# A change to a kernel

A Trainium2 kernel in raw Bass. Each change is traced through the code before it is run; then its result is given, and at the end why.

## The inputs

From the reference program:

~~~python
kernel_name = 'mk_sandwich_d1_jaxref_r2_9c4913'
~~~

The reference program's inputs, by name, type and shape:

~~~text
L0_attn_x: float32 [4, 2048, 512]
L0_attn_Wq: float32 [512, 512]
L0_attn_Wk: float32 [512, 512]
L0_attn_Wv: float32 [512, 512]
L0_attn_Wg: float32 [512, 512]
L0_attn_Wb: float32 [512, 512]
L0_attn_Wa: float32 [16, 512]
L0_attn_dt_bias: float32 [16]
L0_attn_A_log: float32 [16]
L0_attn_norm_w: float32 [32]
L0_attn_Wo: float32 [512, 512]
L0_attn_bo: float32 [512]
L0_ffn_col_emb: float32 [16, 512]
L0_ffn_gate_w1: float32 [512, 256]
L0_ffn_gate_b1: float32 [256]
L0_ffn_gate_w2: float32 [256, 16]
L0_ffn_gate_b2: float32 [16]
L0_ffn_W_cols: float32 [16, 512, 128]
L0_ffn_b_cols: float32 [16, 128]
L0_ffn_proj_w: float32 [2048, 512]
L0_ffn_proj_b: float32 [512]
L0_ffn_ln_g: float32 [512]
L0_ffn_ln_b: float32 [512]
~~~

## The kernel

This version passes the check below. Parts that the changes do not touch are left out, as marked.

~~~python
import math
from contextlib import ExitStack
import concourse.bass as bass
from concourse import mybir
F32 = mybir.dt.float32
I32 = mybir.dt.int32
U32 = mybir.dt.uint32
ALU = mybir.AluOpType
ACT = mybir.ActivationFunctionType
AX = mybir.AxisListType
B, L, D = 4, 2048, 512
H, DH = 16, 32
P = 128
KD = D // P
HP = P // DH
T = 64
NT = L // T
BL = P // T
TB = B // BL
BT = B * T
C = DH
NC = T // C
CS = C // 2
G = KD * B
NP = 5
E, N = 16, 128
HID = 256
ROWS = B * L
XSW = D + 4
SHARE = ROWS + 2 * P
PADROW = E // 2 * SHARE
MQ = 4
NM = -(-(ROWS // P + E - 1) // MQ) * MQ
RSQRT_GUESS = float(0x5f3759df)
NEG = -1.0e30
WID = [CS - 1 - s for s in range(CS - 1)]
# ... lines 37 to 40 left out
GU = G // 2
NW = 3
TURNS = [("pair", 0, 1, i) for i in range(len(PACKS))] + [
    ("xT", 0), ("xT", 1), ("qk", 0), ("rms", 0), ("alpha",), ("qk", 1), ("rms", 1), ("ss", 0)] + [
    ("pair", 1, 0, i) for i in range(len(PACKS))] + [
    ("wo", 0), ("wo", 1), ("qk", 2), ("ss", 1), ("G", 0), ("G", 1), ("qk", 3)] + [
    ("pair", 1, 1, i) for i in range(len(PACKS))] + [
    ("ss", 2), ("gate", 0), ("ss", 3), ("gate", 1), ("beta", 0), ("xfT", 0), ("xfT", 1), ("beta", 1), ("hid",)] + [
    ("pair", 0, 0, i) for i in range(len(PACKS))] + [
    ("v", 0), ("logits",), ("v", 1), ("rank",)]
BANK = {use: n % NW for n, use in enumerate(TURNS)}
class Chain:
    def __init__(self, eng, sem):
        self.eng, self.sem, self.n = eng, sem, 0
    def __call__(self, ins, behind=0):
        self.n += 1
        ins.then_inc(self.sem, 1)
        self.eng.wait_ge(self.sem, self.n - behind)
    def restart(self):
        self.eng.sem_inc(self.sem, -self.n)
        self.n = 0
def sandwich_kernel(nc, x, w_in, wa, dt_bias, a_log, norm_w, wo, bo, col_emb, gw1, gb1, gw2, gb2,
                    w_cols, b_cols, proj_w, proj_b, ln_g, ln_b,
                    c_sq, c_sel, c_mask, c_iota, c_pad, c_tok, c_row, c_col, out, xs_dram):
    with ExitStack() as ctx:
        def sb(name, shape, dt=F32):
            return ctx.enter_context(nc.sbuf_tensor(name, shape, dt))
        def ps(name, shape):
            return ctx.enter_context(nc.psum_tensor(name, shape, F32))
        def sem(name):
            return ctx.enter_context(nc.semaphore(name))
        squares = sb("squares", [P, 5, P])
        ident, blk1, ucum, ustrict, ones = (squares[:, i, :] for i in range(5))
# ... lines 74 to 76 left out
        w_sb = sb("w_sb", [P, KD, NP * D])
        wa_sb = sb("wa_sb", [P, KD, H])
        dtb = sb("dtb", [P, H])
        neg_a = sb("neg_a", [P, H])
        nw = sb("nw", [P, 1])
        wo_sb = sb("wo_sb", [P, KD, D])
        bo_sb = sb("bo_sb", [P, D])
        gw1_sb = sb("gw1_sb", [P, KD, HID])
        gb1_sb = sb("gb1_sb", [P, HID // P])
        gw2_sb = sb("gw2_sb", [P, HID // P, E])
        gb2_sb = sb("gb2_sb", [P, E])
        ceT = sb("ceT", [P, KD, E])
# ... lines 89 to 94 stand in the diff
        stats = sb("stats", [P, TB, 6])
        mv = sb("mv", [P, TB, 2])
        ve = sb("ve", [P, TB])
        rstd = sb("rstd", [P, TB])
        nt1 = sb("nt1", [P, TB])
        nmr = sb("nmr", [P, TB])
        x_rstd = sb("x_rstd", [P, TB])
        x_nmr = sb("x_nmr", [P, TB])
        alog = sb("alog", [P, 4, TB * H])
        la = sb("la", [P, TB, H])
# ... lines 105 to 109 left out
        qr = [sb(f"qr{n}", [P, GU * T]) for n in range(2)]
# ... lines 111 to 115 left out
        A = [sb(f"A{c}", [P, G, 2, C]) for c in range(NC)]
# ... lines 117 to 126 left out
        y = sb("y", [P, TB, D])
        x1 = sb("x1", [P, TB, D])
# ... lines 129 to 135 left out
        slot = sb("slot", [P, TB], I32)
# ... lines 137 to 142 left out
        xfT = xn[:].rearrange("p b d -> p (b d)").rearrange("p (k t) -> p k t", k=KD)
# ... lines 144 to 152 left out
        def side_by_side(flat, at, n, width):
            return [flat[:, at + i * width:at + (i + 1) * width] for i in range(n)]
        wc = [a.rearrange("p (k n) -> p k n", k=KD) for a in side_by_side(w_flat, 0, MQ, D)]
        pw = side_by_side(w_flat, MQ * D, MQ, D)
        pb_sb, lg_sb, lb_sb = side_by_side(w_flat, 2 * MQ * D, 3, D)
        xs = side_by_side(w_flat, (2 * MQ + 3) * D, MQ, XSW)
        pad = w_flat[:, (2 * MQ + 3) * D + MQ * XSW:(2 * MQ + 3) * D + (MQ + 1) * XSW]
        xsb = [a[:, n * D:(n + 1) * D] for a in (vT_flat, beta_flat) for n in range(2)]
        ya = [a[:, n * D:(n + 1) * D] for a in (eg_flat, dec_flat) for n in range(2)]
        z = side_by_side(sel_flat, 0, MQ, D)
# ... lines 163 to 179 stand in the diff
        uq = ps("uq", [P, G, C])
        su = ps("su", [P, G, DH])
        kkq_flat = kkq[:].rearrange("p g a t -> p (g a t)")
        m_tp = [w[:] for w in work[0:2]]
        m_hp = [a[:].rearrange("p g t -> p (g t)")[:, 0:P] for a in (uk, uq)]
        m_yp = [kkq_flat[:, n * D:(n + 1) * D] for n in range(2)]
        loaded = sem("loaded")
        dve_step, act_step, pool_step = sem("dve_step"), sem("act_step"), sem("pool_step")
        names = """x_loaded xt_free xres_loaded x1_free x1_ready store_done
            x_norm_ready norm_ready xn_ready xT_full xT_ready alpha_full la_e_ready la_l_ready la_ready lax_ready
            G_full g_copied gT_ready diff_ready dec_ready eg_ready
            qk_full q_sq_ready ss_full q_r_ready qraw_free kq_free kq_ready_pe kq_ready_p
            v_full beta_full gate_full vb_ready beta_ready vb_free gate_ready sg_free
            pair_full pr_copied pr_ready pairs_free kkq_full kkq_free A_ready kt_ready kd_ready kqd_ready
            uk_full uq_free corr_full delT_ready S_ready S_ready_p su_full Sd_ready o_full
            o_sq_ready rms_full o_r_ready ctx_raw o_copied ctx_ready wo_full zn_ready y_ready
# ... lines 196 to 202 stand in the diff
        work_free = [sem(f"work{i}_free") for i in range(NW)]
        def bank(*use):
            return work[BANK[use]][:]
        def bank_free(*use):
            return work_free[BANK[use]]
        def unit(a, hp):
            return a[:, hp * GU:(hp + 1) * GU]
        def flat(a):
            return a.rearrange("p g t -> p (g t)")
        def per_chunk(a):
            return a.rearrange("p (g c t) -> p g c t", g=GU, c=NC)
        block = ctx.enter_context(nc.Block())
# ... lines 215 to 217 left out
        loads = [
            (squares[:], c_sq), (sel[:], c_sel), (mask[:], c_mask), (iota[:], c_iota), (tok0[:], c_tok), (krow[:], c_row), (col[:], c_col),
# ... lines 220 to 230 left out
        def _(sp):
            for dst, src in loads:
                sp.dma_start(dst, src).then_inc(loaded, 16)
            def load_tokens(i):
                sp.wait_ge(s["xt_free"], 1)
                sp.sem_inc(s["xt_free"], -1)
                for bl in range(BL):
                    sp.dma_start(xt[bl * T:(bl + 1) * T], x_v[bl, bass.ds(i, 1)].rearrange("i t b d -> (i t) b d"))\
                        .then_inc(s["x_loaded"], 16)
            def add_and_store(i):
                sp.wait_ge(s["x1_free"], 1)
                sp.sem_inc(s["x1_free"], -1)
                for bl in range(BL):
                    sp.dma_start(x1[bl * T:(bl + 1) * T], x_v[bl, bass.ds(i, 1)].rearrange("i t b d -> (i t) b d"))\
                        .then_inc(s["xres_loaded"], 16)
                sp.wait_ge(s["x1_ready"], 1)
                sp.sem_inc(s["x1_ready"], -1)
                for bl in range(BL):
                    sp.dma_start(out_v[bl, bass.ds(i, 1)].rearrange("i t b d -> (i t) b d"), x1[bl * T:(bl + 1) * T])\
                        .then_inc(s["store_done"], 16)
                sp.wait_ge(s["store_done"], 16 * BL)
                sp.sem_inc(s["store_done"], -(16 * BL))
            load_tokens(0)
            load_tokens(1)
            with sp.Fori(0, NT - 2) as i:
# ... lines 256 to 260 left out
            sp.wait_ge(s["table_ready"], 1)
            sp.sem_inc(s["table_ready"], -1)
            for dst, src in ((pad, c_pad), (pb_sb, proj_b.partition_broadcast(P)), (lg_sb, ln_g.partition_broadcast(P)),
                             (lb_sb, ln_b.partition_broadcast(P))):
                sp.dma_start(dst, src).then_inc(s["m_pad"], 16)
            sp.wait_ge(s["m_pad"], 64)
            sp.sem_inc(s["m_pad"], -64)
            for e in range(E):
                behind = nc.sync.value_load(cnt[0:1, e:e + 1], min_val=0, max_val=PADROW)
                sp.dma_start(xs_dram[bass.ds(behind, P)], pad).then_inc(s["m_pad"], 16)
            sp.dma_start(xs_dram[PADROW:PADROW + P], pad).then_inc(s["m_pad"], 16)
            sp.wait_ge(s["m_pad"], 16 * (E + 1))
            sp.sem_inc(s["m_pad"], -(16 * (E + 1)))
            sp.wait_ge(s["scat_done"], 16 * TB * NT)
            with sp.Fori(0, NM // MQ) as q:
                for u in range(MQ):
                    e_m = nc.sync.value_load(tab[0:1, 0, bass.ds(q * MQ + u, 1)], min_val=0, max_val=E - 1)
# ... lines 278 to 283 stand in the diff
                    sp.dma_start(wc[u], w_cols[bass.ds(e_m, 1)].rearrange("e (k p) n -> p (e k) n", p=P))\
                        .then_inc(m_wc[u], 16)
                    sp.dma_start(bc[:, u:u + 1], b_cols[bass.ds(e_m, 1)].rearrange("e n o -> (e n) o"))\
                        .then_inc(m_wc[u], 16)
                    sp.dma_start(pw[u], proj_w[bass.ds(e_m, 1)].rearrange("e n d -> (e n) d")).then_inc(m_wc[u], 16)
        @block.tensor
        def _(pe):
            def into(*use):
                pe.wait_ge(bank_free(*use), 1)
                pe.sem_inc(bank_free(*use), -1)
                return bank(*use)
            def project(name, j, hp, half):
# ... lines 296 to 298 left out
                for f in range(KD):
                    mm = pe.matmul(w[:, half * BT:(half + 1) * BT], w_sb[:, f, j * D + hg * P:j * D + (hg + 1) * P],
                                   xT[:, f, :], start=(f == 0), stop=(f == KD - 1))
                if half:
                    mm.then_inc(s[name + "_full"], 1)
# ... lines 304 to 308 left out
            def turn(name, src, n):
                w = into(name, n)
                for half in range(2):
                    f = 2 * n + half
                    for tb in range(TB):
                        mm = pe.transpose(w[:, half * BT + tb * P:half * BT + (tb + 1) * P], src[:, tb, f * P:(f + 1) * P], ident)
                mm.then_inc(s[name + "_full"], 1)
            def on_tiles(half, full, product):
                for g in range(half * GU, (half + 1) * GU):
                    for h in range(HP):
                        mm = product(g, slice(DH * h, DH * h + DH), slice(DH * h, DH * h + CS))
                if half and full:
                    mm.then_inc(s[full], 1)
# ... lines 322 to 327 left out
            def spread_pairs(c, j, i):
                w = into("pair", c, j, i)
                o = 0
                for t0 in PACKS[i]:
                    n = G * WID[t0]
                    mm = pe.matmul(w[:, o:o + n], sel[:, j * CS + t0, :], A[c][:, :, 0, j * CS + t0 + 1:(j + 1) * CS],
                                   start=(o == 0), stop=True, skip_group_check=True)
                    o += n
                mm.then_inc(s["pair_full"], 1)
# ... lines 337 to 368 left out
            def log_alpha(tb):
                w = bank("alpha") if tb else into("alpha")
                for f in range(KD):
                    mm = pe.matmul(w[:, tb * H:(tb + 1) * H], xT[:, f, tb * P:(tb + 1) * P], wa_sb[:, f, :],
                                   start=(f == 0), stop=(f == KD - 1))
                if tb == TB - 1:
                    mm.then_inc(s["alpha_full"], 1)
            def decays(hp):
                w = into("G", hp)
                for half in range(2):
                    hg = 2 * hp + half
                    for tb in range(TB):
                        mm = pe.matmul(w[:, half * BT + tb * P:half * BT + (tb + 1) * P],
                                       lax[:, tb, hg * HP:(hg + 1) * HP, :].rearrange("p h e -> p (h e)"), ucum,
                                       start=True, stop=True)
                mm.then_inc(s["G_full"], 1)
# ... lines 385 to 389 left out
            def output_projection(tb):
                w = into("wo", tb)
                for hg in range(KD):
                    mm = pe.matmul(w, flat(ctxT[:, hg * B + tb * BL:hg * B + (tb + 1) * BL, :]), wo_sb[:, hg, :],
                                   start=(hg == 0), stop=(hg == KD - 1))
                mm.then_inc(s["wo_full"], 1)
            def gate_hidden():
                w = into("hid")
                for n in range(HID // P):
                    for f in range(KD):
                        mm = pe.matmul(w[:, n * BT:(n + 1) * BT], gw1_sb[:, f, n * P:(n + 1) * P], xfT[:, f, :],
                                       start=(f == 0), stop=(f == KD - 1))
                mm.then_inc(s["hid_full"], 1)
            def gate_logits(tb):
# ... lines 404 to 407 left out
                tok = slice(tb * P, (tb + 1) * P)
                for f in range(KD):
                    pe.matmul(w[:, tb * 2 * E:tb * 2 * E + E], xfT[:, f, tok], ceT[:, f, :],
                              start=(f == 0), stop=(f == KD - 1))
                for n in range(HID // P):
                    mm = pe.matmul(w[:, tb * 2 * E + E:(tb + 1) * 2 * E], hT[:, n, tok], gw2_sb[:, n, :],
                                   start=(n == 0), stop=(n == HID // P - 1))
                if tb == TB - 1:
                    mm.then_inc(s["logits_full"], 1)
            def ranks():
# ... lines 418 to 425 left out
                for tb in range(TB):
                    mm = pe.matmul(w[:, TB * E:(TB + 1) * E], ones, oh[:, tb, :], start=False, stop=(tb == TB - 1),
                                   skip_group_check=True)
                mm.then_inc(s["rank_full"], 1)
# ... lines 430 to 574 left out
            pe.wait_ge(loaded, ALL)
            pe.wait_ge(s["ce_n"], 1)
            pe.sem_inc(s["ce_n"], -1)
            for k in range(KD):
                mm = pe.transpose(work[0][:, k * E:(k + 1) * E], ce[:, k * P:(k + 1) * P], ident[0:E, 0:E])
            mm.then_inc(s["ce_T"], 1)
            step(1, False, False, True)
            step(0, True, False, True)
            with pe.Fori(0, NT // 2 - 1):
                step(1, True, True, True)
                step(0, True, True, True)
# ... lines 586 to 619 stand in the diff
            def load_ln_exp():
                nc.scalar.preload_act_table_set("natural_log_exp_and_others")
            def norm_tokens(dst, src, r, nm, ready):
                for tb in range(TB):
                    link(nc.scalar.activation(dst[:, tb, 0:D], src[:, tb, :], ACT.Identity,
                                              scale=r[:, tb:tb + 1], bias=nm[:, tb:tb + 1]))
                    act.sem_inc(ready, 1)
            def copy_pairs(c, j):
                act.wait_ge(s["pairs_free"], 1)
                act.sem_inc(s["pairs_free"], -1)
                for i, pack in enumerate(PACKS):
# ... lines 631 to 633 left out
                    link(nc.scalar.activation(pairs[j][:, OFF[pack[0]]:OFF[pack[0]] + n], bank("pair", c, j, i)[:, 0:n], ACT.Copy))
                    act.sem_inc(bank_free("pair", c, j, i), 1)
                act.sem_inc(s["pr_copied"], 1)
            def copy_outputs(c):
                act.wait_ge(s["o_full"], 1)
                act.sem_inc(s["o_full"], -1)
                link(nc.scalar.activation(oT[:, :, c * C:(c + 1) * C], uq[:], ACT.Copy))
                act.sem_inc(s["uq_free"], 1)
            def copy_turned(name, dst, ready, n):
                act.wait_ge(s[name + "_full"], 1)
                act.sem_inc(s[name + "_full"], -1)
                link(nc.scalar.activation(dst[:, 2 * n:2 * n + 2, :].rearrange("p k t -> p (k t)"), bank(name, n), ACT.Copy))
                act.sem_inc(bank_free(name, n), 1)
                act.sem_inc(ready, 1)
            def copy_and_square(n):
# ... lines 649 to 652 left out
                link(nc.scalar.activation(qraw[n % 2][:], bank("qk", n), ACT.Copy))
# ... lines 654 to 656 left out
            def inverse_norm(n):
                r = qr[n % 2][:]
# ... lines 659 to 662 left out
                nc.scalar.activation(r, r, ACT.Exp, scale=-0.5, **({"bias": lnq[:]} if n < 2 else {}))\
                    .then_inc(s["q_r_ready"], 1)
            def copy_decays(hp, p_next):
# ... lines 666 to 668 left out
                link(nc.scalar.activation(gsb[hp], w, ACT.Copy))
# ... lines 670 to 681 left out
            def inverse_rms(hp):
                r = qr[hp][:]
                act.wait_ge(s["rms_full"], 1)
                act.sem_inc(s["rms_full"], -1)
                link(nc.scalar.activation(r, bank("rms", hp), ACT.Ln, scale=1.0 / DH, bias=eps6[:]))
# ... lines 687 to 692 left out
            def copy_values(hp):
                act.wait_ge(s["v_full"], 1)
                act.sem_inc(s["v_full"], -1)
                link(nc.scalar.activation(flat(unit(vT, hp)), bank("v", hp), ACT.Copy))
                act.sem_inc(bank_free("v", hp), 1)
            def step(p, chain, after, ahead):
# ... lines 699 to 716 left out
                if ahead:
# ... lines 718 to 720 left out
                    nc.scalar.activation(alog[:, 3, :], alog[:, 2, :], ACT.Ln, bias=1.0).then_inc(s["la_l_ready"], 1)
# ... lines 722 to 756 left out
                if after:
# ... lines 758 to 761 left out
                    for tb in range(TB):
                        link(nc.scalar.activation(junk[:, tb, :], xfw[:, tb, 0:D], ACT.Square, accum_out=ssq[:, tb:tb + 1]))
# ... lines 764 to 780 left out
                if after:
                    act.wait_ge(s["hid_full"], 1)
                    act.sem_inc(s["hid_full"], -1)
                    for n in range(HID // P):
                        link(nc.scalar.activation(hT[:, n, :], bank("hid")[:, n * BT:(n + 1) * BT], ACT.Gelu, bias=gb1_sb[:, n:n + 1]))
# ... lines 786 to 807 left out
            link(nc.scalar.activation(neg_a[:], neg_a[:], ACT.Exp))
            act.sem_inc(s["setup_a"], 1)
            link(nc.scalar.activation(junk[0:E, 0, :], ce, ACT.Square, accum_out=ce_s[:, 0:1]))
            act.sem_inc(s["ce_sq"], 1)
            link.restart()
            step(1, False, False, True)
            step(0, True, False, True)
            with act.Fori(0, NT // 2 - 1):
                step(1, True, True, True)
                step(0, True, True, True)
# ... lines 818 to 837 stand in the diff
            link = Chain(pool, pool_step)
            def decay_state(p, c):
                pool.wait_ge(s["S_ready_p"], 1)
                pool.sem_inc(s["S_ready_p"], -1)
                nc.gpsimd.tensor_tensor(Sd[:], S[:], eg_end[p][:, :, c:c + 1].to_broadcast([P, G, DH]), ALU.mult)\
                    .then_inc(s["Sd_ready"], 1)
            def decay_k_and_q(c):
                link(nc.gpsimd.tensor_tensor(kqd[c][:], kq[:, :, c], eg[:, :, c * C:(c + 1) * C].unsqueeze(2).to_broadcast([P, G, 2, C]),
                                             ALU.mult))
                pool.sem_inc(s["kqd_ready"], 1)
            def pairs_times_beta(c, j):
                pool.wait_ge(s["pr_copied"], 1)
                pool.sem_inc(s["pr_copied"], -1)
                for t0 in range(CS - 1):
                    a = pairs[j][:, OFF[t0]:OFF[t0] + G * WID[t0]].rearrange("p (g t) -> p g t", g=G)
                    t = c * C + j * CS + t0 + 1
                    ins = nc.gpsimd.tensor_tensor(a, a, beta[:, :, t:t + WID[t0]], ALU.mult)
                ins.then_inc(s["pr_ready"], 1)
            def step(p, chain, after, ahead, added):
                if chain:
# ... lines 858 to 863 left out
                    for c in range(NC):
                        link(nc.gpsimd.tensor_tensor(kd[c][:], kd[c][:], dec[:, :, c * C + C - 1:c * C + C].to_broadcast([P, G, C]),
                                                     ALU.mult))
                        pool.sem_inc(s["kd_ready"], 1)
                if ahead:
                    pool.wait_ge(s["la_ready"], 1)
                    pool.sem_inc(s["la_ready"], -1)
                    nc.gpsimd.tensor_copy(lax, la[:].unsqueeze(3).to_broadcast([P, TB, H, DH])).then_inc(s["lax_ready"], 1)
                if after:
                    for hp in range(2):
                        pool.wait_ge(s["o_copied"], 1)
                        pool.sem_inc(s["o_copied"], -1)
                        nc.gpsimd.tensor_tensor(unit(ctxT, hp), unit(ctxT, hp), unit(silu[1 - p], hp), ALU.mult)\
# ... lines 877 to 879 left out
                if after:
                    pool.wait_ge(s["xres_loaded"], 16 * BL)
                    pool.sem_inc(s["xres_loaded"], -(16 * BL))
                    for tb in range(TB):
                        pool.wait_ge(s["zn_ready"], 1)
                        pool.sem_inc(s["zn_ready"], -1)
                        link(nc.gpsimd.tensor_tensor(x1[:, tb, :], x1[:, tb, :], y[:, tb, :], ALU.add))
                    pool.sem_inc(s["y_ready"], 1)
                    pool.sem_inc(s["x1_ready"], 1)
                if ahead:
                    for hp in range(2):
# ... lines 891 to 893 left out
                        link(nc.gpsimd.tensor_tensor(d, gsb[hp], gT[hp], ALU.subtract))
                        dt = d.rearrange("p (n t) -> p n t", t=C)
                        link(nc.gpsimd.tensor_tensor(dt, dt, mask[:].unsqueeze(1).to_broadcast([P, GU * NC, C]), ALU.add))
# ... lines 897 to 906 left out
                    pool.wait_ge(s["beta_ready"], 2)
                    pool.sem_inc(s["beta_ready"], -2)
                    pairs_times_beta(0, 0)
                if after:
                    pool.wait_ge(s["slot_ready"], 1)
                    pool.sem_inc(s["slot_ready"], -1)
                    for tb in range(TB):
                        nc.gpsimd.indirect_dma_start(
                            xs_dram, bass.IndirectOffsetOnAxis(ap=slot[:, tb:tb + 1].bitcast(U32), axis=0),
                            xfw[:, tb, :], None).then_inc(s["scat_done"], 16)
# ... lines 917 to 922 stand in the diff
            pool.sem_inc(s["base_ready"], 1)
            for n in ("xt_free", "x1_free", "kkq_free", "uq_free", "sg_free", "S_ready_p"):
                pool.sem_inc(s[n], 1)
            for f in work_free:
                pool.sem_inc(f, 1)
            for n in ("pairs_free", "qraw_free"):
                pool.sem_inc(s[n], 2)
            link.restart()
            ROW = 16 * TB
            step(1, False, False, True, None)
            step(0, True, False, True, None)
            with pool.Fori(0, NT // 2 - 1) as i:
                step(1, True, True, True, i * (2 * ROW) + ROW)
                step(0, True, True, True, i * (2 * ROW) + 2 * ROW)
            step(1, True, True, False, (NT - 1) * ROW)
            step(0, False, True, False, NT * ROW)
# ... lines 939 to 968 stand in the diff
            link = Chain(dve, dve_step)
            v = nc.vector
            turns = (slice(0, G // 2), slice(G // 2, G))
            def rsqrt(r, var, t):
                link(v.tensor_scalar(r.bitcast(I32), var.bitcast(I32), -0.5, RSQRT_GUESS, ALU.mult, ALU.add))
                for _ in range(3):
                    link(v.tensor_tensor(t, r, r, ALU.mult))
                    link(v.scalar_tensor_tensor(t, t, -0.5, var, ALU.mult, ALU.mult))
                    link(v.scalar_tensor_tensor(r, t, 1.5, r, ALU.add, ALU.mult))
            def token_stats(src, tb):
                link(v.bn_stats(stats[:, tb, :], src[:, tb, :]))
                link(v.bn_aggr(mv[:, tb, :], stats[:, tb, :]))
            def token_norm(r, nm, ready):
                link(v.tensor_scalar(ve[:], mv[:, :, 1], 1e-5, None, ALU.add))
                rsqrt(r[:], ve[:], nt1[:])
                link(v.scalar_tensor_tensor(nm[:], mv[:, :, 0], -1.0, r[:], ALU.mult, ALU.mult))
# ... lines 985 to 991 left out
            def decay_products(c):
                dve.wait_ge(s["kkq_full"], 1)
                dve.sem_inc(s["kkq_full"], -1)
                link(v.tensor_tensor(A[c][:], kkq[:], dec[:, :, c * C:(c + 1) * C].unsqueeze(2).to_broadcast([P, G, 2, C]), ALU.mult))
                dve.sem_inc(s["kkq_free"], 1)
                dve.sem_inc(s["A_ready"], 1)
            def solve_half(c, j):
                h = slice(j * CS, (j + 1) * CS)
                th = slice(c * C + j * CS, c * C + (j + 1) * CS)
                for g in turns:
                    link(v.tensor_tensor(Ut[:, g], vT[:, g, th], uk[:, g, h], ALU.subtract), behind=1)
                for g in turns:
                    link(v.tensor_tensor(U[:, g, h], Ut[:, g], beta[:, g, th], ALU.mult), behind=1)
# ... lines 1005 to 1009 left out
                for t0 in range(CS - 1):
                    n, at = WID[t0], j * CS + t0
                    pr = pairs[j][:, OFF[t0]:OFF[t0] + G * n].rearrange("p (g t) -> p g t", g=G)
                    for g in turns:
                        link(v.tensor_tensor(Ut[:, g, 0:n], pr[:, g], U[:, g, at:at + 1].to_broadcast([P, G // 2, n]),
                                             ALU.mult), behind=1)
                    for g in turns:
                        link(v.tensor_tensor(U[:, g, at + 1:at + 1 + n], U[:, g, at + 1:at + 1 + n], Ut[:, g, 0:n],
                                             ALU.subtract), behind=1)
# ... lines 1019 to 1022 left out
            def add_to_state():
# ... lines 1024 to 1027 left out
                link(v.tensor_tensor(S[:], Sd[:], su[:], ALU.add))
                dve.sem_inc(s["S_ready"], 1)
                dve.sem_inc(s["S_ready_p"], 1)
            def scale(n):
# ... lines 1032 to 1034 left out
                link(v.tensor_tensor(unit(kq, hp)[:, :, :, 1 - j, :], per_chunk(qraw[n % 2][:]), per_chunk(qr[n % 2][:]), ALU.mult))
# ... lines 1036 to 1038 left out
            def alpha_argument():
                dve.wait_ge(s["alpha_full"], 1)
                dve.sem_inc(s["alpha_full"], -1)
                link(v.tensor_tensor(alog[:, 0, :].rearrange("p (b h) -> p b h", b=TB),
                                     bank("alpha")[:, 0:TB * H].rearrange("p (b h) -> p b h", b=TB),
                                     dtb[:].unsqueeze(1).to_broadcast([P, TB, H]), ALU.add))
                dve.sem_inc(bank_free("alpha"), 1)
                link(v.scalar_tensor_tensor(alog[:, 1, :], alog[:, 0, :], -1.0, alog[:, 0, :], ALU.mult, ALU.max))
                dve.sem_inc(s["la_e_ready"], 1)
            def log_alpha():
                dve.wait_ge(s["la_l_ready"], 1)
                dve.sem_inc(s["la_l_ready"], -1)
                link(v.scalar_tensor_tensor(alog[:, 1, :], alog[:, 0, :], 0.0, alog[:, 3, :], ALU.max, ALU.add))
                link(v.tensor_tensor(la[:], alog[:, 1, :].rearrange("p (b h) -> p b h", b=TB),
                                     neg_a[:].unsqueeze(1).to_broadcast([P, TB, H]), ALU.mult))
                dve.sem_inc(s["la_ready"], 1)
            def normed_outputs(hp):
                dve.wait_ge(s["o_r_ready"], 1)
                dve.sem_inc(s["o_r_ready"], -1)
                link(v.scalar_tensor_tensor(flat(unit(ctxT, hp)), flat(unit(oT, hp)), nw[:], qr[hp][:], ALU.mult, ALU.mult))
                dve.sem_inc(s["ctx_raw"], 1)
                dve.sem_inc(s["o_copied"], 1)
            def choose_columns():
# ... lines 1062 to 1064 left out
                link(v.tensor_tensor(lt[:, 1], lw[:, :, 1, :], gb2_sb[:].unsqueeze(1).to_broadcast([P, TB, E]), ALU.add))
                dve.sem_inc(s["lg_ready"], 1)
                link(v.tensor_tensor(lt[:, 0], lw[:, :, 0, :], rstd[:].unsqueeze(2).to_broadcast([P, TB, E]), ALU.mult))
# ... lines 1068 to 1070 left out
                link(v.tensor_scalar(lt[:, 1], lt[:, 1], 0.5, 0.5, ALU.mult, ALU.add))
                link(v.tensor_tensor(lt[:, 0], lt[:, 0], lt[:, 1], ALU.add))
                link(v.tensor_reduce(l1[:, 0, :], lt[:, 0], AX.X, ALU.max))
                link(v.tensor_tensor(lt[:, 2], lt[:, 0], l1[:, 0, :].unsqueeze(2).to_broadcast([P, TB, E]), ALU.subtract))
                dve.sem_inc(s["d_ready"], 1)
                link(v.tensor_scalar(lt[:, 4], lt[:, 2], 0.0, -float(E), ALU.is_ge, ALU.mult))
                link(v.tensor_tensor(lt[:, 4], lt[:, 4], iota[:].unsqueeze(1).to_broadcast([P, TB, E]), ALU.add))
                link(v.tensor_reduce(l1[:, 1, :], lt[:, 4], AX.X, ALU.min))
                link(v.tensor_tensor(oh[:], lt[:, 4], l1[:, 1, :].unsqueeze(2).to_broadcast([P, TB, E]), ALU.is_equal))
# ... lines 1080 to 1082 left out
                link(v.tensor_reduce(l1[:, 2, :], lt[:, 3], AX.X, ALU.add))
                link(v.reciprocal(xfw[:, :, D], l1[:, 2, :]))
                link(v.tensor_copy(xfw[:, :, D + 1], tokf[:]))
                link(v.tensor_scalar(tokf[:], tokf[:], float(T), None, ALU.add))
                link(v.memset(xfw[:, :, D + 2:XSW], 0.0))
            def rows_of_tokens():
# ... lines 1089 to 1091 left out
                link(v.tensor_tensor(lt[:, 5], w[:, 0:TB * E].rearrange("p (b e) -> p b e", b=TB),
                                     base[:].unsqueeze(1).to_broadcast([P, TB, E]), ALU.add))
                link(v.tensor_tensor(base[:], base[:], w[:, TB * E:(TB + 1) * E], ALU.add))
                dve.sem_inc(bank_free("rank"), 1)
                link(v.tensor_tensor(lt[:, 5], lt[:, 5], col[:, 1, :].unsqueeze(1).to_broadcast([P, TB, E]), ALU.mult))
                link(v.tensor_tensor(lt[:, 5], lt[:, 5], col[:, 0, :].unsqueeze(1).to_broadcast([P, TB, E]), ALU.add))
                link(v.tensor_tensor(lt[:, 5], lt[:, 5], oh[:], ALU.mult))
                link(v.tensor_reduce(slotf[:], lt[:, 5], AX.X, ALU.add))
                link(v.tensor_copy(slot[:], slotf[:]))
                dve.sem_inc(s["slot_ready"], 1)
            def step(p, chain, after, ahead):
# ... lines 1103 to 1128 left out
                if after:
                    for tb in range(TB):
                        dve.wait_ge(s["wo_full"], 1)
                        dve.sem_inc(s["wo_full"], -1)
                        link(v.tensor_tensor(y[:, tb, :], bank("wo", tb), bo_sb[:], ALU.add))
# ... lines 1134 to 1156 left out
                if ahead:
                    scale(2)
                    scale(3)
                    for hp in range(2):
                        dve.wait_ge(s["gate_ready"], 1)
                        dve.sem_inc(s["gate_ready"], -1)
                        link(v.tensor_tensor(flat(unit(silu[1 - p], hp)), bank("gate", hp), sg[:], ALU.mult))
# ... lines 1164 to 1174 left out
                if after:
# ... lines 1176 to 1178 left out
                    rsqrt(rstd[:], ve[:], nt1[:])
# ... lines 1180 to 1187 left out
            link(v.memset(lnq[:], -0.5 * math.log(DH)))
# ... lines 1189 to 1191 left out
            link(v.tensor_scalar(neg_a[:], neg_a[:], -1.0, None, ALU.mult))
# ... lines 1193 to 1195 left out
            rsqrt(ce_s[:, 2:3], ce_s[:, 1:2], ce_s[:, 3:4])
            link(v.tensor_scalar(ce, ce, ce_s[:, 2:3], None, ALU.mult))
# ... lines 1198 to 1200 left out
            link(v.tensor_copy(ceT[:].rearrange("p k e -> p (k e)"), work[0][:, 0:KD * E]))
            dve.wait_ge(s["base_ready"], 1)
            dve.sem_inc(s["base_ready"], -1)
            link(v.tensor_copy(tokf[:], tok0[:]))
            next_tokens_norm()
            link.restart()
            step(1, False, False, True)
            step(0, True, False, True)
            with dve.Fori(0, NT // 2 - 1):
                step(1, True, True, True)
                step(0, True, True, True)
# ... lines 1212 to 1218 stand in the diff
            link(v.tensor_reduce(tb[:, 0, :], tb2[:], AX.X, ALU.add))
            link(v.tensor_copy(tb[:, 1, :], tb[:, 0, :]))
            for e in range(1, E):
                link(v.tensor_tensor(tb[:, 1, e:e + 1], tb[:, 1, e:e + 1], tb[:, 1, e - 1:e], ALU.add))
            link(v.tensor_tensor(tb2[:], tb[:, 1, :].unsqueeze(2).to_broadcast([P, E, P]),
                                 krow[:].unsqueeze(1).to_broadcast([P, E, P]), ALU.is_le))
            link(v.tensor_reduce(tabf[:, 1, :], tb2[:].rearrange("p e m -> p m e"), AX.X, ALU.add))
            for n, step in ((2, tb[:, 0, :]), (3, col[:, 3, :]), (4, col[:, 4, :])):
                link(v.tensor_tensor(tb3[:], tb2[:], step.unsqueeze(2).to_broadcast([P, E, P]), ALU.mult))
                link(v.tensor_reduce(tabf[:, n, :], tb3[:].rearrange("p e m -> p m e"), AX.X, ALU.add))
            link(v.tensor_tensor(tabf[:, 2, :], krow[:], tabf[:, 2, :], ALU.subtract))
            link(v.tensor_scalar(tabf[:, 4, :], tabf[:, 4, :], 1.0, float(P), ALU.add, ALU.mult))
            link(v.tensor_tensor(tabf[:, 4, :], tabf[:, 4, :], tabf[:, 2, :], ALU.mult))
# ... lines 1232 to 1267 stand in the diff
    e = np.arange(E)
    front, sign = e // 2 * SHARE, 1 - 2 * (e % 2)
    first = np.where(e % 2, front + SHARE - 1, front)
    behind = np.where(e % 2, first + 1 - P, first)
    return np.stack([first, sign, behind, np.diff(behind, append=PADROW), np.diff(sign, append=0)])
def constants():
    import numpy as np
    p = np.arange(P)
    same = (p[:, None] // DH) == (p[None, :] // DH)
    squares = np.stack([np.eye(P), same, same & (p[:, None] <= p[None, :]), p[:, None] < p[None, :],
# ... lines 1278 to 1282 left out
    pad[:, D + 1] = 2 * ROWS
    tok = (np.arange(TB)[None, :] * BL + p[:, None] // T) * L + p[:, None] % T
    row = np.broadcast_to(p, (P, P))
    col = np.broadcast_to(column_rows(), (P, 5, E))
    return {n: np.ascontiguousarray(a, dtype=np.float32) for n, a in
            dict(c_sq=squares, c_sel=sel, c_mask=mask, c_iota=iota, c_pad=pad, c_tok=tok, c_row=row, c_col=col).items()}
def kernel(**inputs):
# ... lines 1290 to 1293 left out
    laid = {
# ... lines 1295 to 1299 left out
        "w_cols": a["ffn_W_cols"], "b_cols": a["ffn_b_cols"][:, :, None], "proj_w": a["ffn_proj_w"].reshape(E, N, D),
# ... lines 1301 to 1304 left out
    for name, v in laid.items():
        arrays[f"in_{name}"] = v = np.ascontiguousarray(v)
        args[name] = nc.dram_tensor(f"in_{name}", v.shape, mybir.dt.from_np(v.dtype), kind="ExternalInput").ap()
    out = nc.dram_tensor("out", (B, L, D), F32, kind="ExternalOutput").ap()
# ... lines 1309 to 1311 left out
~~~

## The check

Each version is built for the chip and then run in the instruction-level simulator with its race detector on. The run must end, and the outputs must be finite and agree with the reference within bounds. A version can fail by a data race, a semaphore race, a deadlock, NaN or inf, wrong values, a read of memory that it has not written, or a refusal by the build. The simulator fills memory that was never written with NaN and refuses most reads of bytes that still belong to an earlier tile. The race detector takes semaphore waits and drains, with what follows from them, as order. Queue order serves between TensorE's matmuls and transposes, except in the row-tile case below; on another engine it does not order a compute instruction's write after an earlier compute instruction's read, whatever the distance. It also counts as data races, when nothing orders them, two engines on one PSUM bank and 32-partition quadrant, reads included; two matmuls from different row tiles of one tiling mode into one bank and quadrant; and two Pool instructions in which different Q7 cores both read or both write the same 16 partitions, the cores being counted from each operand's start partition. A wait on an engine's compute instruction covers its earlier compute instructions. Most reads of SBUF or PSUM bytes last written under another tensor's name are refused, padding included.

## Change 1, to the kernel above

~~~diff
--- before.py
+++ after.py
@@ -89,6 +89,7 @@
         ce_s = sb("ce_s", [E, 4])
         eps6 = sb("eps6", [P, 1])
         lnq = sb("lnq", [P, 1])
+        minus_half = sb("minus_half", [P, 1])
         xt = sb("xt", [P, TB, D])
         xn = sb("xn", [P, TB, D])
         xT = sb("xT", [P, KD, BT])
@@ -163,17 +164,27 @@
         xsT = [a.rearrange("p (k t) -> p k t", k=KD) for a in side_by_side(kq_flat, 0, 2, D)]
         hm = side_by_side(kq_flat, 2 * D, 2, P)
         tb2, tb3 = (a.rearrange("p (e m) -> p e m", e=E) for a in side_by_side(sel_flat, 0, 2, E * P))
-        tb = sb("tb", [P, 10, E])
         krow = sb("krow", [P, P])
         col = sb("col", [P, 5, E])
-        tab = sb("tab", [P, 2, P], I32)
-        cnt = sb("cnt", [P, E], I32)
-        toki = sb("toki", [P, MQ], I32)
-        bc = sb("bc", [P, MQ])
-        mst = sb("mst", [P, 2, 6])
-        mmv = sb("mmv", [P, 2, 2])
-        ms = sb("ms", [P, 2, MQ, 2])
-        mt = sb("mt", [P, 3, 2])
+        at = 0
+        def in_qr(*shape, dt=F32):
+            nonlocal at
+            n = math.prod(shape)
+            a, at = qr[0][:, at:at + n], at + n
+            dims = {f"d{i}": d for i, d in enumerate(shape)}
+            names = " ".join(dims)
+            return a.bitcast(dt).rearrange(f"p ({names}) -> p {names}", **dims)
+        tb = in_qr(3, E)
+        tab = in_qr(2, P, dt=I32)
+        cnt = in_qr(E, dt=I32)
+        toki = in_qr(MQ, dt=I32)
+        bc = in_qr(MQ)
+        wtok = in_qr(MQ, 2)
+        mst = in_qr(2, 6)
+        ymv = in_qr(MQ, 2)
+        yr = in_qr(MQ)
+        zmv = in_qr(MQ, 2)
+        zr = in_qr(MQ)
         work = [ps(f"work{i}", [P, 512]) for i in range(NW)]
         kkq = ps("kkq", [P, G, 2, C])
         uk = ps("uk", [P, G, C])
@@ -196,7 +207,7 @@
             xf_ready xfT_full xfT_ready ss_ready hid_full h_ready logits_full lg_ready sig_ready d_ready e_ready
             oh_ready rank_full slot_ready scat_done
             ce_sq ce_n ce_T base_ready setup_v setup_a table_ready
-            m_xs_p m_xsb m_t m_t_free m_xsT m_h m_h_free m_hm m_y m_y_free m_n m_free m_wfree m_add m_pad
+            m_xs_p m_xsb m_t m_t_free m_xsT m_h m_h_free m_hm m_y m_y_free m_v m_r m_n m_free m_t_done m_wfree m_add m_pad
             """.split()
         s = {n: sem(n) for n in names}
         m_xs, m_wc = ([sem(f"{n}{u}") for u in range(MQ)] for n in ("m_xs", "m_wc"))
@@ -278,6 +289,8 @@
                     r_m = nc.sync.value_load(tab[0:1, 1, bass.ds(q * MQ + u, 1)], min_val=0, max_val=PADROW)
                     sp.wait_ge(s["m_free"], 1)
                     sp.sem_inc(s["m_free"], -1)
+                    sp.wait_ge(s["m_t_done"], 1)
+                    sp.sem_inc(s["m_t_done"], -1)
                     sp.dma_start(xs[u], xs_dram[bass.ds(r_m, P)]).then_inc(m_xs[u], 16)
                     sp.wait_ge(s["m_wfree"], 1)
                     sp.sem_inc(s["m_wfree"], -1)
@@ -586,34 +599,36 @@
             step(1, True, True, False)
             step(0, False, True, False)
             with pe.Fori(0, NM // MQ):
-                for pair in range(MQ // 2):
-                    tiles = (2 * pair, 2 * pair + 1)
-                    for u in tiles:
-                        pe.wait_ge(m_xs[u], 16)
-                        pe.sem_inc(m_xs[u], -16)
-                        pe.sem_inc(s["m_xs_p"], 1)
-                        pe.wait_ge(s["m_t_free"], 1)
-                        pe.sem_inc(s["m_t_free"], -1)
-                        for f in range(KD):
-                            mm = pe.transpose(m_tp[u % 2][:, f * P:(f + 1) * P], xs[u][:, f * P:(f + 1) * P], ident)
-                        mm.then_inc(s["m_t"], 1)
-                    for u in tiles:
-                        pe.wait_ge(m_wc[u], 48)
-                        pe.sem_inc(m_wc[u], -48)
-                        pe.wait_ge(s["m_xsT"], 1)
-                        pe.sem_inc(s["m_xsT"], -1)
-                        pe.wait_ge(s["m_h_free"], 1)
-                        pe.sem_inc(s["m_h_free"], -1)
-                        for f in range(KD):
-                            mm = pe.matmul(m_hp[u % 2], wc[u][:, f, :], xsT[u % 2][:, f, :],
-                                           start=(f == 0), stop=(f == KD - 1))
-                        mm.then_inc(s["m_h"], 1)
-                    for u in tiles:
-                        pe.wait_ge(s["m_hm"], 1)
-                        pe.sem_inc(s["m_hm"], -1)
-                        pe.wait_ge(s["m_y_free"], 1)
-                        pe.sem_inc(s["m_y_free"], -1)
-                        pe.matmul(m_yp[u % 2], hm[u % 2], pw[u], start=True, stop=True).then_inc(s["m_y"], 1)
+                def turn_rows(u):
+                    pe.wait_ge(m_xs[u], 16)
+                    pe.sem_inc(m_xs[u], -16)
+                    pe.sem_inc(s["m_xs_p"], 1)
+                    pe.wait_ge(s["m_t_free"], 1)
+                    pe.sem_inc(s["m_t_free"], -1)
+                    for f in range(KD):
+                        mm = pe.transpose(m_tp[u % 2][:, f * P:(f + 1) * P], xs[u][:, f * P:(f + 1) * P], ident)
+                    mm.then_inc(s["m_t"], 1)
+                def neurons(u):
+                    pe.wait_ge(m_wc[u], 48)
+                    pe.sem_inc(m_wc[u], -48)
+                    pe.wait_ge(s["m_xsT"], 1)
+                    pe.sem_inc(s["m_xsT"], -1)
+                    pe.wait_ge(s["m_h_free"], 1)
+                    pe.sem_inc(s["m_h_free"], -1)
+                    for f in range(KD):
+                        mm = pe.matmul(m_hp[u % 2], wc[u][:, f, :], xsT[u % 2][:, f, :],
+                                       start=(f == 0), stop=(f == KD - 1))
+                    mm.then_inc(s["m_h"], 1)
+                def columns_result(u):
+                    pe.wait_ge(s["m_hm"], 1)
+                    pe.sem_inc(s["m_hm"], -1)
+                    pe.wait_ge(s["m_y_free"], 1)
+                    pe.sem_inc(s["m_y_free"], -1)
+                    pe.matmul(m_yp[u % 2], hm[u % 2], pw[u], start=True, stop=True).then_inc(s["m_y"], 1)
+                for stage, u in ((turn_rows, 0), (turn_rows, 1), (neurons, 0), (neurons, 1), (turn_rows, 2), (columns_result, 0),
+                                 (turn_rows, 3), (columns_result, 1), (neurons, 2), (neurons, 3), (columns_result, 2),
+                                 (columns_result, 3)):
+                    stage(u)
         @block.scalar
         def _(act):
             link = Chain(act, act_step)
@@ -818,20 +833,22 @@
             step(1, True, True, False)
             step(0, False, True, False)
             with act.Fori(0, NM // MQ):
-                for pair in range(MQ // 2):
-                    tiles = (2 * pair, 2 * pair + 1)
-                    for u in tiles:
-                        act.wait_ge(s["m_t"], 1)
-                        act.sem_inc(s["m_t"], -1)
-                        link(nc.scalar.activation(xsT[u % 2].rearrange("p k t -> p (k t)"), m_tp[u % 2], ACT.Copy))
-                        act.sem_inc(s["m_t_free"], 1)
-                        act.sem_inc(s["m_xsT"], 1)
-                    for u in tiles:
-                        act.wait_ge(s["m_h"], 1)
-                        act.sem_inc(s["m_h"], -1)
-                        link(nc.scalar.activation(hm[u % 2], m_hp[u % 2], ACT.Gelu, bias=bc[:, u:u + 1]))
-                        act.sem_inc(s["m_h_free"], 1)
-                        act.sem_inc(s["m_hm"], 1)
+                def copy_turned_rows(u):
+                    act.wait_ge(s["m_t"], 1)
+                    act.sem_inc(s["m_t"], -1)
+                    act.sem_inc(s["m_t_done"], 1)
+                    link(nc.scalar.activation(xsT[u % 2].rearrange("p k t -> p (k t)"), m_tp[u % 2], ACT.Copy))
+                    act.sem_inc(s["m_t_free"], 1)
+                    act.sem_inc(s["m_xsT"], 1)
+                def activate(u):
+                    act.wait_ge(s["m_h"], 1)
+                    act.sem_inc(s["m_h"], -1)
+                    link(nc.scalar.activation(hm[u % 2], m_hp[u % 2], ACT.Gelu, bias=bc[:, u:u + 1]))
+                    act.sem_inc(s["m_h_free"], 1)
+                    act.sem_inc(s["m_hm"], 1)
+                for stage, u in ((copy_turned_rows, 0), (copy_turned_rows, 1), (activate, 0), (activate, 1),
+                                 (copy_turned_rows, 2), (copy_turned_rows, 3), (activate, 2), (activate, 3)):
+                    stage(u)
                 link.restart()
         @block.gpsimd
         def _(pool):
@@ -917,6 +934,7 @@
                     pool.wait_ge(s["scat_done"], added)
                 link.restart()
             pool.wait_ge(loaded, ALL)
+            link(nc.gpsimd.memset(minus_half[:], -0.5))
             link(nc.gpsimd.memset(S[:], 0.0))
             pool.sem_inc(s["S_ready"], 1)
             link(nc.gpsimd.memset(base[:], 0.0))
@@ -939,30 +957,43 @@
             def add_bias(u):
                 pool.wait_ge(s["m_xs_p"], 1)
                 pool.sem_inc(s["m_xs_p"], -1)
-                nc.gpsimd.tensor_tensor(xsb[u], xs[u][:, 0:D], pb_sb, ALU.add).then_inc(s["m_xsb"], 1)
-            def four_tiles(q, last):
+                link(nc.gpsimd.tensor_copy(wtok[:, u, :], xs[u][:, D:D + 2]))
+                link(nc.gpsimd.tensor_tensor(xsb[u], xs[u][:, 0:D], pb_sb, ALU.add))
+                pool.sem_inc(s["m_xsb"], 1)
+                pool.sem_inc(s["m_free"], 1)
+            def inverse_std(r, mv, pair):
+                two = slice(2 * pair, 2 * pair + 2)
+                link(nc.gpsimd.tensor_scalar(r[:, two], mv[:, two, 1], 1e-5, None, ALU.add))
+                link(nc.gpsimd.tensor_tensor(r[:, two], r[:, two], minus_half[:].to_broadcast([P, 2]), ALU.pow))
+            def four_tiles(last, added):
+                for pair in range(MQ // 2):
+                    pool.wait_ge(s["m_v"], 1)
+                    pool.sem_inc(s["m_v"], -1)
+                    inverse_std(yr, ymv, pair)
+                    pool.sem_inc(s["m_r"], 1)
                 for pair in range(MQ // 2):
                     tiles = (2 * pair, 2 * pair + 1)
-                    if pair:
-                        pool.wait_ge(s["m_add"], q * (16 * MQ) + 32)
-                    if not (last and pair):
-                        for u in tiles:
-                            add_bias((u + 2) % MQ)
+                    if added is not None:
+                        pool.wait_ge(s["m_add"], added - 32 + 32 * pair)
+                    link(nc.gpsimd.tensor_copy(toki[:, tiles[0]:tiles[1] + 1], wtok[:, tiles[0]:tiles[1] + 1, 1]))
+                    pool.wait_ge(s["m_n"], 1)
+                    pool.sem_inc(s["m_n"], -1)
+                    inverse_std(zr, zmv, pair)
                     for u in tiles:
-                        pool.wait_ge(s["m_n"], 1)
-                        pool.sem_inc(s["m_n"], -1)
-                        link(nc.gpsimd.tensor_scalar(z[u], ya[u], ms[:, 0, u, 0:1], ms[:, 1, u, 0:1], ALU.mult, ALU.add))
-                        link(nc.gpsimd.tensor_copy(toki[:, u:u + 1], xs[u][:, D + 1:D + 2]))
-                        pool.sem_inc(s["m_free"], 1)
+                        link(nc.gpsimd.tensor_scalar(z[u], ya[u], zmv[:, u, 0:1], zr[:, u:u + 1], ALU.subtract, ALU.mult))
                         nc.gpsimd.indirect_dma_start(
                             out_rows, bass.IndirectOffsetOnAxis(ap=toki[:, u:u + 1].bitcast(U32), axis=0), z[u], None,
                             bounds_check=ROWS - 1, oob_is_err=False, compute_op=ALU.add).then_inc(s["m_add"], 16)
+                    if not last:
+                        for u in tiles:
+                            add_bias(u)
                 link.restart()
-            for u in range(2):
+            for u in range(MQ):
                 add_bias(u)
-            with pool.Fori(0, NM // MQ - 1) as q:
-                four_tiles(q, False)
-            four_tiles(NM // MQ - 1, True)
+            four_tiles(False, None)
+            with pool.Fori(0, NM // MQ - 2) as q:
+                four_tiles(False, q * (16 * MQ) + 16 * MQ)
+            four_tiles(True, (NM // MQ - 1) * (16 * MQ))
             pool.wait_ge(s["m_add"], 16 * NM)
         @block.vector
         def _(dve):
@@ -1212,7 +1243,7 @@
             step(1, True, True, False)
             step(0, False, True, False)
             link(v.tensor_tensor(tb[:, 2, :], base[:], col[:, 1, :], ALU.mult))
-            link(v.tensor_tensor(cnt[:], tb[:, 2, :], col[:, 2, :], ALU.add))
+            link(v.tensor_tensor(cnt, tb[:, 2, :], col[:, 2, :], ALU.add))
             link(v.tensor_scalar(tabf[:, 0, :], krow[:], float(P), None, ALU.mult))
             link(v.tensor_tensor(tb2[:], base[:].unsqueeze(2).to_broadcast([P, E, P]),
                                  tabf[:, 0, :].unsqueeze(1).to_broadcast([P, E, P]), ALU.is_gt))
@@ -1232,36 +1263,32 @@
             link(v.tensor_tensor(tab[:, 1, :], tabf[:, 3, :], tabf[:, 4, :], ALU.add))
             link(v.tensor_scalar(tab[:, 0, :], tabf[:, 1, :], float(E - 1), None, ALU.min))
             dve.sem_inc(s["table_ready"], 1)
-            for n, free in (("m_free", MQ), ("m_wfree", MQ), ("m_t_free", 2), ("m_h_free", 2), ("m_y_free", 2)):
+            for n, free in (("m_free", MQ), ("m_t_done", MQ), ("m_wfree", MQ), ("m_t_free", 2), ("m_h_free", 2), ("m_y_free", 2)):
                 dve.sem_inc(s[n], free)
             link.restart()
             with dve.Fori(0, NM // MQ):
-                def row_stats(u):
+                def row_stats(mv, u):
                     link(v.bn_stats(mst[:, u % 2], ya[u]))
-                    link(v.bn_aggr(mmv[:, u % 2], mst[:, u % 2]))
-                def row_rsqrt(r):
-                    link(v.tensor_scalar(mt[:, 0], mmv[:, :, 1], 1e-5, None, ALU.add))
-                    rsqrt(r, mt[:, 0], mt[:, 1])
+                    link(v.bn_aggr(mv[:, u], mst[:, u % 2]))
                 for pair in range(MQ // 2):
-                    tiles = (2 * pair, 2 * pair + 1)
-                    for u in tiles:
+                    for u in (2 * pair, 2 * pair + 1):
                         dve.wait_ge(s["m_xsb"], 1)
                         dve.sem_inc(s["m_xsb"], -1)
                         dve.wait_ge(s["m_y"], 1)
                         dve.sem_inc(s["m_y"], -1)
                         dve.sem_inc(s["m_wfree"], 1)
-                        link(v.scalar_tensor_tensor(ya[u], m_yp[u % 2], xs[u][:, D:D + 1], xsb[u], ALU.mult, ALU.add))
+                        link(v.scalar_tensor_tensor(ya[u], m_yp[u % 2], wtok[:, u, 0:1], xsb[u], ALU.mult, ALU.add))
                         dve.sem_inc(s["m_y_free"], 1)
-                        row_stats(u)
-                    row_rsqrt(mt[:, 2])
-                    for u in tiles:
-                        link(v.scalar_tensor_tensor(ya[u], ya[u], mmv[:, u % 2, 0:1], lg_sb, ALU.subtract, ALU.mult))
-                        link(v.scalar_tensor_tensor(ya[u], ya[u], mt[:, 2, u % 2:u % 2 + 1], lb_sb, ALU.mult, ALU.add))
-                        row_stats(u)
-                    r = ms[:, 0, 2 * pair:2 * pair + 2, 0]
-                    row_rsqrt(r)
-                    link(v.scalar_tensor_tensor(ms[:, 1, 2 * pair:2 * pair + 2, 0], mmv[:, :, 0], -1.0, r, ALU.mult, ALU.mult))
-                    dve.sem_inc(s["m_n"], 2)
+                        row_stats(ymv, u)
+                    dve.sem_inc(s["m_v"], 1)
+                for pair in range(MQ // 2):
+                    dve.wait_ge(s["m_r"], 1)
+                    dve.sem_inc(s["m_r"], -1)
+                    for u in (2 * pair, 2 * pair + 1):
+                        link(v.scalar_tensor_tensor(ya[u], ya[u], ymv[:, u, 0:1], lg_sb, ALU.subtract, ALU.mult))
+                        link(v.scalar_tensor_tensor(ya[u], ya[u], yr[:, u:u + 1], lb_sb, ALU.mult, ALU.add))
+                        row_stats(zmv, u)
+                    dve.sem_inc(s["m_n"], 1)
                 link.restart()
 def column_rows():
     import numpy as np
~~~

### Trace

1. Hunks in order.
 - `minus_half` [P,1] is added in SBUF.
 - `tb`, `tab`, `cnt`, `toki`, `bc`, `mst` move into `qr[0]`. New `wtok`, `ymv`, `yr`, `zmv`, `zr` join them; `mmv`, `ms`, `mt` go.
 - Semaphores `m_v`, `m_r`, `m_t_done` are added.
 - SP waits on `m_t_done` as well as `m_free` before reloading `xs[u]`.
 - PE and ACT stages of the final loop are reordered (`work[0..1]`, `uk`, `uq`, `kkq`).
 - Pool gains a memset of `minus_half`. `add_bias` also copies to `wtok` and raises `m_free`; `inverse_std` uses `ALU.pow`; `four_tiles` has new `m_add` waits.
 - DVE splits into two passes joined by `m_v`/`m_r`, and `m_n` now rises once per pair.

2. Space in `qr[0]`: GU = 8 and T = 64 give 512 words. The views take 48 (`tb`), 256 (`tab`), 16, 4, 4, 8 (`wtok`), 12, 8, 4, 8, 4, which is 372 in all. `tb` shrinks from 10 rows to 3, and the printed uses are rows 0, 1 and 2. `nonlocal at` binds the `at = 0` of the kernel function. Every view carries the name of `qr[0]`, so no foreign-name read arises from the views themselves.

3. Do late users of `qr[0]` collide with the table writes? The printed DVE reader is `normed_outputs`, linked on DVE before `tb[:, 2, :]` is written. ACT's Ln/Exp writes precede `o_r_ready`, which DVE waits for. Some step lines are left out; nothing printed touches `qr[0]` later. SP's `bc` load and Pool's `wtok` copy come after `table_ready`, directly or through `m_xs_p`.

4. Can SP overwrite `xs[u]` too early? Its readers are PE's transposes, and Pool's `wtok` copy and bias add. Pool raises `m_free` after both links. ACT raises `m_t_done` after `act.wait_ge(s["m_t"], 1)`. DVE now reads `wtok[:, u, 0:1]` and not `xs`. Both counts start at 4, and the fifth SP wait needs tile 0 from each producer. This reload is ordered.

5. PE order is T0 T1 N0 N1 T2 C0 T3 C1 N2 N3 C2 C3; ACT order is copy0 copy1 act0 act1 copy2 copy3 act2 act3.
 - Copy2 overwrites `xsT[0]`: act0 has waited on `m_h` of N0, the reader.
 - act2 overwrites `hm[0]`: it waits for N2's `m_h`, and C0 precedes N2. The Trainium skill's TensorE page has matmuls complete in program order, so C0 has read it. act3 follows C1 in the same way.
 - T2 writes `work[0]` after copy0 through `m_t_free`; N2 writes `uk` after act0 through `m_h_free`; C2 writes the first half of `kkq` after DVE's `m_y_free`. The banks are protected.

6. Is there a cycle? Before the first `four_tiles`, Pool needs `m_xs_p` four times. T3 lies behind C0, which needs act0 and an initial `m_y_free`, neither from Pool. DVE's first pass needs four `m_xsb`, already given, and C0 to C3. Pool then answers `m_v` with `m_r`. For trip k+1, `add_bias(3)` in trip k needs T3 of k+1. That needs weights released by DVE's first pass of k and `xs` released by Pool in trip k-1 and by ACT in trip k. No cycle. NM = 80, so the trips are 1 + 18 + 1 = 20, and `add_bias` runs 4 + 19*4 = 80 times, as often as PE raises `m_xs_p`.

7. Buffers between Pool and DVE. `ya[0]` of trip k+1 is written after `m_xsb`, which Pool raises after z[0] of k was linked. `xsb[u]` and `wtok` are rewritten after `m_n`, so DVE's reads are over; the `toki` copy from `wtok` is linked before. `ymv` is rewritten after `m_r`, `zmv` after the next `m_r`, `yr` after `m_n`. These all hold.

8. New operands: `inverse_std` runs on Pool with SBUF operands, base variance + 1e-5 > 0, so no NaN by its arithmetic. The Trainium skill does not say whether Pool takes `pow`; this stays a small build risk. `minus_half` is written and linked by Pool in setup.

9. The `m_add` waits. Each scatter raises `m_add` by 16. z[u] and `toki[:, u]` may be rewritten only when the old scatter from them has finished.
 - First trip (`added` None): four scatters, 64 increments issued, no wait needed.
 - Second trip, q = 0, `added` = 64. Pair 0 waits for `added - 32 + 32 * pair` = 32, with 64 already issued. It then rewrites `toki[:, 0:2]` and z[0], z[1].
 - Pair 1 waits for 64, with 96 issued.
 - Last trip: `added` = 1216; waits are 1184 with 1216 issued, then 1216 with 1248 issued.

10. Does 32 mean that tiles 0 and 1 of the first trip are finished? Only if scatters complete in issue order. All four share one semaphore, and each is counted engine by engine. The Trainium skill's page on DMA says that two DMAs in flight sharing one semaphore can satisfy such a wait with the later one's early completions, and that nothing orders DMAs across the 16 engines. So 32 can be met with increments of tiles 2 and 3 while a scatter from z[0] or `toki[:, 0]` is still reading.

11. Does another wait close it? `m_n`, `m_v` and `m_xsb` come from compute and say nothing about scatters. The removed code had `if pair: pool.wait_ge(s["m_add"], q * (16 * MQ) + 32)`, at which point exactly q*64 + 32 had been issued, so that wait was met only when everything had landed. Other printed DMA waits, such as `store_done` at 16*BL and `m_pad` at 16*(E+1), also ask for all that was issued. The new waits leave 32 increments outstanding, on every trip after the first.

12. Weighing: the ambiguous wait at 32 in the second trip comes first. Its consequence is an unordered write of `toki` and z against the scatter's reads, which a checker may name as a data race instead. If same-queue scatters are credited in order, the rest holds and it would pass; `pow` is a lesser risk. The forecast is a semaphore race on `m_add`.

Verdict before the run: it fails with a semaphore race (chance of passing: 30 in 100).

### Result

The version failed with a semaphore race.

~~~text
SemaphoreRace: Pool (I-7356) waits for semaphore $208 m_add >= 32, which can be met by Pool (I-7275) (incremented it to 16), Pool (I-7280) (incremented it to 32) and also by Pool (I-7309) (incremented it to 48), Pool (I-7314) (incremented it to 64): on hardware the wait may pass after either.
~~~

## Trying a fix

Step 10 found it. `$208 m_add >= 32`, waited for by Pool (I-7356), is the second trip's pair 0 wait from `added - 32 + 32 * pair`; I-7275 and I-7280 are the scatters of tiles 0 and 1, I-7309 and I-7314 those of tiles 2 and 3. Each pair needs its own semaphore, which also keeps the other pair's scatters in flight.

~~~diff
--- before.py
+++ after.py
@@ -208,8 +208,9 @@
             oh_ready rank_full slot_ready scat_done
             ce_sq ce_n ce_T base_ready setup_v setup_a table_ready
-            m_xs_p m_xsb m_t m_t_free m_xsT m_h m_h_free m_hm m_y m_y_free m_v m_r m_n m_free m_t_done m_wfree m_add m_pad
+            m_xs_p m_xsb m_t m_t_free m_xsT m_h m_h_free m_hm m_y m_y_free m_v m_r m_n m_free m_t_done m_wfree m_pad
             """.split()
         s = {n: sem(n) for n in names}
         m_xs, m_wc = ([sem(f"{n}{u}") for u in range(MQ)] for n in ("m_xs", "m_wc"))
+        m_add = [sem(f"m_add{pair}") for pair in range(MQ // 2)]
         work_free = [sem(f"work{i}_free") for i in range(NW)]
         def bank(*use):
@@ -975,5 +976,5 @@
                     tiles = (2 * pair, 2 * pair + 1)
                     if added is not None:
-                        pool.wait_ge(s["m_add"], added - 32 + 32 * pair)
+                        pool.wait_ge(m_add[pair], added)
                     link(nc.gpsimd.tensor_copy(toki[:, tiles[0]:tiles[1] + 1], wtok[:, tiles[0]:tiles[1] + 1, 1]))
                     pool.wait_ge(s["m_n"], 1)
@@ -984,5 +985,5 @@
                         nc.gpsimd.indirect_dma_start(
                             out_rows, bass.IndirectOffsetOnAxis(ap=toki[:, u:u + 1].bitcast(U32), axis=0), z[u], None,
-                            bounds_check=ROWS - 1, oob_is_err=False, compute_op=ALU.add).then_inc(s["m_add"], 16)
+                            bounds_check=ROWS - 1, oob_is_err=False, compute_op=ALU.add).then_inc(m_add[pair], 16)
                     if not last:
                         for u in tiles:
@@ -993,7 +994,8 @@
             four_tiles(False, None)
             with pool.Fori(0, NM // MQ - 2) as q:
-                four_tiles(False, q * (16 * MQ) + 16 * MQ)
-            four_tiles(True, (NM // MQ - 1) * (16 * MQ))
-            pool.wait_ge(s["m_add"], 16 * NM)
+                four_tiles(False, q * 32 + 32)
+            four_tiles(True, (NM // MQ - 1) * 32)
+            for done in m_add:
+                pool.wait_ge(done, NM // MQ * 32)
         @block.vector
         def _(dve):
~~~

Each semaphore gains 32 per trip. The second trip waits for 32 of 32 issued, the last for 608 of 608, and the end for 640 on each, so every wait needs both scatters of its own pair to have landed; their successors are issued behind the wait. One semaphore more should fit. The remaining risk is a left-out use of `m_add`, or a later fault in values or order that the early stop hid. Chance of passing: 86 in 100.

The patched version passed the check.

The pass confirms that no semaphore race remains on the new `m_add[pair]` waits and that the check finds no other fault behind the first; the patched version was not run on a chip. Separate semaphores are not the only cure: a wait on one semaphore for all that both pairs had issued would have removed the race too, but would also have waited for the other pair's scatters. The patch cures the fault: each wait asks for all that its own pair has issued. It gives up nothing of the change, since one pair's scatters may still be in flight while Pool rewrites the other pair's `z` and `toki`, at the price of one more semaphore.

## Why change 1 failed

The deciding rule is the one on the Trainium skill's DMA page that step 10 cites: with two DMAs in flight on one semaphore, a count below all that has been issued does not tell which has landed. Before the change, the wait for q*64 + 32 stood where exactly that much had been issued. By that page a chip is exposed too: an unfinished scatter may still read `z` while Pool overwrites it.

The trace in hindsight. Steps 9 and 10 decided it, and step 11 rightly finds no other wait that closes it.

Step 1 is wrong that the ACT stages are reordered: the code before the change already ran them as copy0 copy1 act0 act1 copy2 copy3 act2 act3, and of the two engines only PE has a new order.

Step 3 rested partly on left-out lines of the step bodies. It is also wrong to name `normed_outputs` as the printed DVE reader of `qr[0]`: `scale` reads `per_chunk(qr[n % 2][:])` as well. That read is linked on DVE before the table writes too, so the conclusion stands.

The doubt in step 8 about Pool taking `pow` is settled for build and simulator, since the patched version keeps that line and passed; the chip is not run. The cycle and buffer checks of steps 4 to 7 agree with that pass.

To carry over. When a change lets later DMAs on a semaphore be issued before a wait on it, compare the awaited value with the total issued by then. If more is issued, and nothing orders the surplus after the increments that the wait counts, wait for all that is issued or give each group that is waited for separately its own semaphore.
